# A change to a kernel

A Trainium2 kernel in raw Bass. Each change is traced through the code before it is run; then its result is given, and at the end why.

## The inputs

From the reference program:

~~~python
kernel_name = 'mk_adj_preln_d1_adj_r2_e95156'
_drawn_inputs = setup_inputs
def setup_inputs(seed: int=0):
    np.random.seed(seed)
    _w = jnp.asarray
    def _rec_inputs():
        import jax
        import jax.numpy as jnp
        _gk = jax.random.key(seed)
        x = -0.0005207 + 1.001 * jax.random.normal(jax.random.fold_in(_gk, 1), (4096, 128), jnp.float32)
        _w = (1.0 + jnp.arange(4096, dtype=jnp.float32)) ** (-0.5)
        _w = _w / _w.mean()
        _pij = jnp.clip(0.000488281 * _w[:, None] * _w[None, :], 0.0, 1.0)
        _a = jax.random.uniform(jax.random.fold_in(_gk, 2), (4096, 4096)) < _pij
        _a = jnp.logical_or(_a, jnp.eye(4096, dtype=bool))
        _af = _a.astype(jnp.float32)
        _af = _af * jax.random.uniform(jax.random.fold_in(_gk, 3), (4096, 4096), jnp.float32, 0.05, 1)
        adj = _af
        return (x, adj)
    x, adj = _rec_inputs()
    def _L0_gnn_setup():
        import jax, jax.numpy as jnp
        import numpy as np
        N = 4096
        D = 128
        L = 3
        def _cxin_conv(x, a, eps, W, b):
            ax = a @ x
            h = ax + (1.0 + eps[0]) * ax
            for i in range(L):
                h = jax.nn.relu(h @ W[i].T + b[i])
            return h
        key = jax.random.key(seed)
        ks = jax.random.split(key, 8)
        s = 1.0 / np.sqrt(D)
        return {'x1': jax.random.normal(ks[0], (N, D), jnp.float32), 'x2': jax.random.normal(ks[1], (N, D), jnp.float32), 'G1': jax.random.uniform(ks[2], (N, N), jnp.float32), 'G2': jax.random.uniform(ks[3], (N, N), jnp.float32), 'eps1': jnp.zeros((1,), jnp.float32), 'eps2': jnp.zeros((1,), jnp.float32), 'W1': jax.random.normal(ks[4], (L, D, D), jnp.float32) * s, 'b1': jnp.zeros((L, D), jnp.float32), 'W2': jax.random.normal(ks[5], (L, D, D), jnp.float32) * s, 'b2': jnp.zeros((L, D), jnp.float32), 'Wm': jax.random.normal(ks[6], (D, 2 * D), jnp.float32) * (1.0 / np.sqrt(2 * D)), 'bm': jnp.zeros((D,), jnp.float32)}
    _L0_gnn_all = _L0_gnn_setup()
    _L0_gnn_in = {k: v for k, v in _L0_gnn_all.items() if k in ('x2', 'eps1', 'eps2', 'W1', 'b1', 'W2', 'b2', 'Wm', 'bm')}
    del _L0_gnn_all
    return {'x': x, 'adj': adj, 'L0_gnn_x2': _L0_gnn_in['x2'], 'L0_gnn_eps1': _L0_gnn_in['eps1'], 'L0_gnn_eps2': _L0_gnn_in['eps2'], 'L0_gnn_W1': _L0_gnn_in['W1'], 'L0_gnn_b1': _L0_gnn_in['b1'], 'L0_gnn_W2': _L0_gnn_in['W2'], 'L0_gnn_b2': _L0_gnn_in['b2'], 'L0_gnn_Wm': _L0_gnn_in['Wm'], 'L0_gnn_bm': _L0_gnn_in['bm']}
def setup_inputs(seed=0):
    import zlib
    import numpy as np
    out = dict(_drawn_inputs(seed))
    spreads = {'L0_gnn_b1': (0.0, 0.1), 'L0_gnn_b2': (0.0, 0.1), 'L0_gnn_bm': (0.0, 0.1)}
    factors = {}
    for name, (base, spread) in spreads.items():
        noise = np.random.default_rng([zlib.crc32(name.encode()), seed]).standard_normal(out[name].shape)
        drawn = base * np.exp(spread * noise) if base else spread * noise
        out[name] = jnp.asarray(drawn.astype(out[name].dtype))
    for name, factor in factors.items():
        out[name] = (out[name] * factor).astype(out[name].dtype)
    return out
~~~

## The kernel

This version passes the check below.

~~~python
from contextlib import ExitStack
import concourse.bass as bass
from concourse import mybir
def gnn_layer_kernel(nc, adj_tiles, x_tiles, x2_tiles, x_t, w_t, bias_t, eps, out_t):
    F32 = mybir.dt.float32
    F32R = mybir.dt.float32r
    ALU = mybir.AluOpType
    ACT = mybir.ActivationFunctionType
    UNITS_ALL, P, UNIT_COLS = adj_tiles.shape
    D = x_t.shape[0]
    N = x_t.shape[1]
    CW = 512
    JB = UNIT_COLS // CW
    CHUNKS = N // CW
    U = UNITS_ALL // CHUNKS
    BLOCKS = N // P
    RING = 4
    LAYERS = 3
    STEPS = LAYERS + 1
    MATS = 2 * LAYERS + 2
    LN_EPS = 1e-5
    BRANCH_ORDER = (1, 0)
    FIRST_BRANCH = BRANCH_ORDER[0]
    assert U % RING == 0 and U == 8
    FINE_LOADS = 3
    FINE_SIGNALS = JB - 1
    X_SLOTS = 4
    WARM_UP = 12
    LAYER_AFTER = {1: 0, 3: 1, 5: 2}
    MERGE_AFTER = 6
    OPERAND_AFTER = {1: 0, 3: 1, 5: 2, 7: 3}
    LAST = CHUNKS - 1
    LAST_LAYER_AFTER = {0: 0, 1: 1, 2: 2}
    LAST_MERGE_AFTER = 3
    LAST_OPERAND_AFTER = {1: 0, 3: 1, 4: 2, 5: 3}
    SPLIT_FROM = 4
    ACT_QUARTERS, DVE_QUARTERS = (0, 2), (1, 3)
    QUARTERS = 4
    QUARTER = CW // QUARTERS
    with ExitStack() as ctx:
        def sb(name, shape, dt=F32):
            return ctx.enter_context(nc.sbuf_tensor(name, shape, dt))
        def bank(name):
            return ctx.enter_context(nc.psum_tensor(name, [P, CW], F32))
        def sem(name):
            return ctx.enter_context(nc.semaphore(name))
        adj_raw = sb("adj_raw", [P, RING, UNIT_COLS])
        adj_hi = sb("adj_hi", [P, RING, UNIT_COLS], F32R)
        adj_lo = sb("adj_lo", [P, RING, UNIT_COLS], F32R)
        feat_hi = sb("feat_hi", [P, 2, BLOCKS, D], F32R)
        feat_lo = sb("feat_lo", [P, 2, BLOCKS, D], F32R)
        x_rows = sb("x_rows", [P, X_SLOTS, JB, D])
        x2_rows = sb("x2_rows", [P, X_SLOTS, JB, D])
        stats = sb("stats", [P, JB, 6])
        mean_var = sb("mean_var", [P, JB, 2])
        var_eps = sb("var_eps", [P, JB])
        std = sb("std", [P, JB])
        rstd0 = sb("rstd0", [P, JB])
        newton = sb("newton", [P, JB])
        rstd = sb("rstd", [P, JB])
        shift = sb("shift", [P, JB])
        w_raw = sb("w_raw", [P, MATS, D])
        w_hi = sb("w_hi", [P, MATS, D], F32R)
        w_lo = sb("w_lo", [P, MATS, D], F32R)
        bias = sb("bias", [P, MATS - 1])
        eps_sb = sb("eps_sb", [P, 2])
        ax_scale = sb("ax_scale", [P, 2])
        root_of_zero = sb("root_of_zero", [P, 1])
        zeros = sb("zeros", [P, CW], mybir.dt.bfloat16)
        act_f = sb("act_f", [P, 2, CW])
        act_hi = sb("act_hi", [P, 2, CW], F32R)
        act_lo = sb("act_lo", [P, 2, CW], F32R)
        x_res = sb("x_res", [P, CW])
        y_sb = sb("y_sb", [P, CW])
        acc = [bank(f"acc{b}") for b in range(2)]
        hidden = [bank(f"hidden{b}") for b in range(2)]
        merged = bank("merged")
        hidden_quarter = [hidden[0], bank("hidden_quarter1"), hidden[1], bank("hidden_quarter3")]
        merged_pair = [merged, bank("merged_pair")]
        raw_loaded = [sem(f"raw_loaded{s}") for s in range(RING)]
        fine_loaded = [sem(f"fine_loaded{s}") for s in range(FINE_LOADS * FINE_SIGNALS)]
        x_loaded = [sem(f"x_loaded{s}") for s in range(X_SLOTS)]
        x2_loaded = [sem(f"x2_loaded{s}") for s in range(X_SLOTS)]
        w_loaded = sem("w_loaded")
        bias_loaded = sem("bias_loaded")
        eps_loaded = sem("eps_loaded")
        res_loaded = sem("res_loaded")
        out_stored = sem("out_stored")
        hi_made = sem("hi_made")
        lo_made = sem("lo_made")
        fine_hi_made = sem("fine_hi_made")
        fine_lo_made = sem("fine_lo_made")
        zeros_made = sem("zeros_made")
        unit_used = sem("unit_used")
        stats_step = sem("stats_step")
        var_made = sem("var_made")
        std_made = sem("std_made")
        rstd_made = sem("rstd_made")
        feat1_hi_made = sem("feat1_hi_made")
        relu_made = sem("relu_made")
        feat2_hi_made = sem("feat2_hi_made")
        feat1_lo_made = sem("feat1_lo_made")
        feat2_lo_made = sem("feat2_lo_made")
        w_hi_made = sem("w_hi_made")
        w_lo_made = sem("w_lo_made")
        scale_made = sem("scale_made")
        first_acc_done = sem("first_acc_done")
        hidden_done = [sem(f"hidden_done{b}") for b in range(2)]
        act_hi_made = [sem(f"act_hi_made{b}") for b in range(2)]
        act_f_made = [sem(f"act_f_made{b}") for b in range(2)]
        act_lo_made = [sem(f"act_lo_made{b}") for b in range(2)]
        merged_done = sem("merged_done")
        y_made = sem("y_made")
        quarter_f_made = [sem(f"quarter_f_made{q}") for q in range(QUARTERS)]
        quarter_done = [sem(f"quarter_done{q}") for q in range(QUARTERS)]
        pair_y_made = [sem(f"pair_y_made{p}") for p in range(2)]
        pair_stored = [sem(f"pair_stored{p}") for p in range(2)]
        def f32(ap):
            return ap.bitcast(F32)
        def quarter(q):
            return slice(q * QUARTER, (q + 1) * QUARTER)
        def pair(p):
            return slice(2 * p * QUARTER, 2 * (p + 1) * QUARTER)
        first, late = BRANCH_ORDER
        block = ctx.enter_context(nc.Block())
        @block.sync
        def _(sp):
            def load_unit(c, u):
                if not (isinstance(c, int) and c * U + u < RING):
                    sp.wait_ge(lo_made, c * U + (u + 1 - RING))
                sp.dma_start(adj_raw[:, u % RING, :], adj_tiles[c * U + u]).then_inc(raw_loaded[u % RING], 16)
            def load_x(u):
                if u >= X_SLOTS:
                    sp.wait_ge(feat1_lo_made, u + 1 - X_SLOTS)
                sp.dma_start(x_rows[:, u % X_SLOTS], x_tiles[u]).then_inc(x_loaded[u % X_SLOTS], 16)
            for u in range(U):
                load_x(u)
                if u >= X_SLOTS:
                    sp.wait_ge(feat2_lo_made, u + 1 - X_SLOTS)
                sp.dma_start(x2_rows[:, u % X_SLOTS], x2_tiles[u]).then_inc(x2_loaded[u % X_SLOTS], 16)
                if u < FINE_LOADS:
                    for j in range(JB):
                        cols = slice(j * CW, (j + 1) * CW)
                        done = fine_loaded[u * FINE_SIGNALS + j] if j < FINE_SIGNALS else raw_loaded[u]
                        sp.dma_start(adj_raw[:, u, cols], adj_tiles[u][:, cols]).then_inc(done, 16)
                else:
                    load_unit(0, u)
                if u == U - 2:
                    sp.dma_start(w_raw[:, :, :], w_t).then_inc(w_loaded, 16)
                    sp.dma_start(bias[:, :], bias_t).then_inc(bias_loaded, 16)
                    sp.dma_start(eps_sb[:, :], eps.partition_broadcast(P)).then_inc(eps_loaded, 16)
            with sp.Fori(1, CHUNKS) as c:
                for u in range(U):
                    load_unit(c, u)
            sp.wait_ge(pair_y_made[0], 1)
            sp.dma_start(out_t[:, N - CW:N - 2 * QUARTER], y_sb[:, pair(0)]).then_inc(pair_stored[0], 16)
            sp.wait_ge(pair_stored[0], 16)
            sp.wait_ge(pair_stored[1], 16)
        @block.gpsimd
        def _(pool):
            for u in range(U):
                rows = slice(u * JB, (u + 1) * JB)
                pool.wait_ge(x2_loaded[u % X_SLOTS], 16 * (u // X_SLOTS + 1))
                pool.wait_ge(feat2_hi_made, u + 1)
                nc.gpsimd.tensor_tensor(feat_lo[:, 1, rows, :], x2_rows[:, u % X_SLOTS], f32(feat_hi[:, 1, rows, :]),
                                        ALU.subtract).then_inc(feat2_lo_made, 1)
                pool.wait_ge(feat1_hi_made, u + 1)
                pool.wait_ge(relu_made, u + 1)
                nc.gpsimd.tensor_tensor(feat_lo[:, 0, rows, :], x_rows[:, u % X_SLOTS], f32(feat_hi[:, 0, rows, :]),
                                        ALU.subtract).then_inc(feat1_lo_made, 1)
            pool.wait_ge(w_loaded, 16)
            nc.gpsimd.tensor_copy(w_hi[:, :, :], w_raw[:, :, :]).then_inc(w_hi_made, 1)
            pool.wait_ge(w_hi_made, 1)
            nc.gpsimd.tensor_tensor(w_lo[:, :, :], w_raw[:, :, :], f32(w_hi[:, :, :]),
                                    ALU.subtract).then_inc(w_lo_made, 1)
            pool.dma_start(x_res[:, :], x_t[:, 0:CW]).then_inc(res_loaded, 16)
            with pool.Fori(0, CHUNKS - 1) as c:
                pool.wait_ge(y_made, c + 1)
                pool.dma_start(out_t[:, bass.ds(c * CW, CW)], y_sb[:, :]).then_inc(out_stored, 16)
                pool.wait_ge(out_stored, 16 * (c + 1))
                pool.dma_start(x_res[:, :], x_t[:, bass.ds(c * CW + CW, CW)]).then_inc(res_loaded, 16)
            pool.wait_ge(out_stored, 16 * (CHUNKS - 1))
        @block.scalar
        def _(act):
            def high_of_unit(c, u):
                act.wait_ge(raw_loaded[u % RING], 16 * (c * (U // RING) + (u // RING + 1)))
                if not (isinstance(c, int) and c * U + u < RING):
                    act.wait_ge(unit_used, c * U + (u + 1 - RING))
                nc.scalar.activation(adj_hi[:, u % RING, :], adj_raw[:, u % RING, :], ACT.Copy).then_inc(hi_made, 1)
            def source(m, k, b):
                if k > 0:
                    act.wait_ge(hidden_done[b], m * LAYERS + k)
                    return hidden[b], dict(func=ACT.Relu, bias=bias[:, b * LAYERS + k - 1:b * LAYERS + k])
                if b == FIRST_BRANCH:
                    act.wait_ge(first_acc_done, m + 1)
                else:
                    act.wait_ge(unit_used, m * U + U)
                return acc[b], dict(func=ACT.Identity, scale=ax_scale[:, b:b + 1])
            def branch_operand(m, k, b):
                src, how = source(m, k, b)
                nc.scalar.activation(act_hi[:, b, :], src[:, :], **how).then_inc(act_hi_made[b], 1)
                nc.scalar.activation(act_f[:, b, :], src[:, :], **how).then_inc(act_f_made[b], 1)
            def operand(m, k):
                for b in BRANCH_ORDER:
                    branch_operand(m, k, b)
            def fine_high(u, j):
                slot, cols = u % RING, slice(j * CW, (j + 1) * CW)
                last = j == FINE_SIGNALS
                if u < FINE_LOADS and not last:
                    act.wait_ge(fine_loaded[u * FINE_SIGNALS + j], 16)
                else:
                    act.wait_ge(raw_loaded[slot], 16 * (u // RING + 1))
                if u >= RING:
                    act.wait_ge(unit_used, u + 1 - RING)
                nc.scalar.activation(adj_hi[:, slot, cols], adj_raw[:, slot, cols], ACT.Copy).then_inc(
                    hi_made if last else fine_hi_made, 1)
            def high_of_x2(u):
                act.wait_ge(x2_loaded[u % X_SLOTS], 16 * (u // X_SLOTS + 1))
                nc.scalar.activation(feat_hi[:, 1, u * JB:(u + 1) * JB, :], x2_rows[:, u % X_SLOTS],
                                     ACT.Copy).then_inc(feat2_hi_made, 1)
            def std_of_x(u):
                act.wait_ge(var_made, u + 1)
                nc.scalar.activation(std[:, :], var_eps[:, :], ACT.Sqrt).then_inc(std_made, 1)
            def rectify(u):
                act.wait_ge(rstd_made, u + 1)
                for j in range(JB):
                    xs = x_rows[:, u % X_SLOTS, j, :]
                    last = nc.scalar.activation(xs, xs, ACT.Relu, bias=shift[:, j:j + 1], scale=rstd[:, j:j + 1])
                last.then_inc(relu_made, 1)
                act.wait_ge(relu_made, u + 1)
                nc.scalar.activation(feat_hi[:, 0, u * JB:(u + 1) * JB, :], x_rows[:, u % X_SLOTS],
                                     ACT.Copy).then_inc(feat1_hi_made, 1)
            act.wait_ge(zeros_made, 1)
            nc.scalar.activation(root_of_zero[:, :], zeros[:, 0:1], ACT.Sqrt)
            for u in range(U):
                high_of_x2(u)
                std_of_x(u)
                for j in range(JB):
                    fine_high(u, j)
                rectify(u)
            act.wait_ge(bias_loaded, 16)
            act.wait_ge(scale_made, 1)
            with act.Fori(1, LAST) as c:
                for u in range(U):
                    high_of_unit(c, u)
                    if u in OPERAND_AFTER:
                        operand(c - 1, OPERAND_AFTER[u])
            for u in range(U):
                high_of_unit(LAST, u)
                if u in LAST_OPERAND_AFTER:
                    operand(LAST - 1, LAST_OPERAND_AFTER[u])
            for k in range(STEPS):
                branch_operand(LAST, k, first)
            act.wait_ge(unit_used, CHUNKS * U)
            for q in range(QUARTERS):
                nc.scalar.activation(act_f[:, late, quarter(q)], acc[late][:, quarter(q)], ACT.Identity,
                                     scale=ax_scale[:, late:late + 1]).then_inc(quarter_f_made[q], 1)
            for l in range(LAYERS):
                for q in ACT_QUARTERS:
                    act.wait_ge(quarter_done[q], l + 1)
                    nc.scalar.activation(act_f[:, late, quarter(q)], hidden_quarter[q][:, 0:QUARTER], ACT.Relu,
                                         bias=bias[:, late * LAYERS + l:late * LAYERS + l + 1]).then_inc(
                                             quarter_f_made[q], 1)
            act.wait_ge(pair_y_made[1], 1)
            act.dma_start(out_t[:, N - 2 * QUARTER:N], y_sb[:, pair(1)]).then_inc(pair_stored[1], 16)
            act.wait_ge(pair_stored[1], 16)
        @block.vector
        def _(dve):
            chain = [0]
            def step(ins):
                chain[0] += 1
                ins.then_inc(stats_step, 1)
                dve.wait_ge(stats_step, chain[0])
            def low_of_unit(c, u):
                dve.wait_ge(raw_loaded[u % RING], 16 * (c * (U // RING) + (u // RING + 1)))
                dve.wait_ge(hi_made, c * U + (u + 1))
                if not (isinstance(c, int) and c * U + u < RING):
                    dve.wait_ge(unit_used, c * U + (u + 1 - RING))
                nc.vector.tensor_tensor(adj_lo[:, u % RING, :], adj_raw[:, u % RING, :], f32(adj_hi[:, u % RING, :]),
                                        ALU.subtract).then_inc(lo_made, 1)
            def low_of_branch(m, k, b):
                dve.wait_ge(act_hi_made[b], m * STEPS + (k + 1))
                dve.wait_ge(act_f_made[b], m * STEPS + (k + 1))
                nc.vector.tensor_tensor(act_lo[:, b, :], act_f[:, b, :], f32(act_hi[:, b, :]),
                                        ALU.subtract).then_inc(act_lo_made[b], 1)
            def low_of_operand(m, k):
                for b in BRANCH_ORDER:
                    low_of_branch(m, k, b)
            def result(m):
                dve.wait_ge(merged_done, m + 1)
                dve.wait_ge(res_loaded, 16 * (m + 1))
                nc.vector.scalar_tensor_tensor(y_sb[:, :], merged[:, :], bias[:, MATS - 2:MATS - 1], x_res[:, :],
                                               ALU.add, ALU.add).then_inc(y_made, 1)
            def variances(u):
                dve.wait_ge(x_loaded[u % X_SLOTS], 16 * (u // X_SLOTS + 1))
                for j in range(JB):
                    last = nc.vector.bn_stats(stats[:, j, :], x_rows[:, u % X_SLOTS, j, :])
                step(last)
                for j in range(JB):
                    last = nc.vector.bn_aggr(mean_var[:, j, :], stats[:, j, :])
                step(last)
                nc.vector.tensor_scalar(var_eps[:, :], mean_var[:, :, 1], LN_EPS, None, ALU.add).then_inc(var_made, 1)
            def scale_and_shift(u):
                r0, nt = rstd0[:, :], newton[:, :]
                dve.wait_ge(std_made, u + 1)
                step(nc.vector.reciprocal(r0, std[:, :]))
                step(nc.vector.tensor_tensor(nt, r0, r0, ALU.mult))
                step(nc.vector.scalar_tensor_tensor(nt, nt, -0.5, var_eps[:, :], ALU.mult, ALU.mult))
                step(nc.vector.scalar_tensor_tensor(rstd[:, :], nt, 1.5, r0, ALU.add, ALU.mult))
                nc.vector.scalar_tensor_tensor(shift[:, :], mean_var[:, :, 0], -1.0, rstd[:, :],
                                               ALU.mult, ALU.mult).then_inc(rstd_made, 1)
            def fine_low(u, j):
                slot, cols = u % RING, slice(j * CW, (j + 1) * CW)
                last = j == FINE_SIGNALS
                if u < FINE_LOADS and not last:
                    dve.wait_ge(fine_loaded[u * FINE_SIGNALS + j], 16)
                else:
                    dve.wait_ge(raw_loaded[slot], 16 * (u // RING + 1))
                if last:
                    dve.wait_ge(hi_made, u + 1)
                else:
                    dve.wait_ge(fine_hi_made, u * FINE_SIGNALS + j + 1)
                if u >= RING:
                    dve.wait_ge(unit_used, u + 1 - RING)
                nc.vector.tensor_tensor(adj_lo[:, slot, cols], adj_raw[:, slot, cols], f32(adj_hi[:, slot, cols]),
                                        ALU.subtract).then_inc(lo_made if last else fine_lo_made, 1)
            nc.vector.memset(zeros[:, :], 0.0).then_inc(zeros_made, 1)
            for u in range(U):
                variances(u)
                scale_and_shift(u)
                for j in range(JB):
                    fine_low(u, j)
            dve.wait_ge(eps_loaded, 16)
            dve.wait_ge(bias_loaded, 16)
            nc.vector.tensor_scalar(ax_scale[:, :], eps_sb[:, :], 1.0, 1.0, ALU.add, ALU.add).then_inc(scale_made, 1)
            with dve.Fori(1, LAST) as c:
                for u in range(U):
                    low_of_unit(c, u)
                    if u in OPERAND_AFTER:
                        low_of_operand(c - 1, OPERAND_AFTER[u])
                result(c - 1)
            for u in range(U):
                low_of_unit(LAST, u)
                if u in LAST_OPERAND_AFTER:
                    low_of_operand(LAST - 1, LAST_OPERAND_AFTER[u])
            result(LAST - 1)
            for k in range(STEPS):
                low_of_branch(LAST, k, first)
            for l in range(LAYERS):
                for q in DVE_QUARTERS:
                    dve.wait_ge(quarter_done[q], l + 1)
                    nc.vector.tensor_scalar(act_f[:, late, quarter(q)], hidden_quarter[q][:, 0:QUARTER],
                                            bias[:, late * LAYERS + l:late * LAYERS + l + 1], 0.0,
                                            ALU.add, ALU.max).then_inc(quarter_f_made[q], 1)
            dve.wait_ge(res_loaded, 16 * CHUNKS)
            for p in range(2):
                for q in (2 * p, 2 * p + 1):
                    dve.wait_ge(quarter_done[q], LAYERS + 1)
                nc.vector.scalar_tensor_tensor(y_sb[:, pair(p)], merged_pair[p][:, 0:2 * QUARTER],
                                               bias[:, MATS - 2:MATS - 1], x_res[:, pair(p)],
                                               ALU.add, ALU.add).then_inc(pair_y_made[p], 1)
        @block.tensor
        def _(pe):
            def product(out, lhs_hi, lhs_lo, rhs_hi, rhs_lo, start, stop, lo_ready):
                nc.tensor.matmul(out, lhs_lo, rhs_hi, start=start, stop=False)
                nc.tensor.matmul(out, lhs_hi, rhs_hi, start=False, stop=False)
                if lo_ready is not None:
                    pe.wait_ge(*lo_ready)
                return nc.tensor.matmul(out, lhs_hi, rhs_lo, start=False, stop=stop)
            def columns(u, j):
                return u % RING, slice(j * CW, (j + 1) * CW)
            def first_aggregate(u, b):
                fine = b == FIRST_BRANCH
                pe.wait_ge(feat2_hi_made if b else feat1_hi_made, u + 1)
                if not fine:
                    pe.wait_ge(hi_made, u + 1)
                for j in range(JB):
                    if fine and j < FINE_SIGNALS:
                        pe.wait_ge(fine_hi_made, u * FINE_SIGNALS + j + 1)
                    elif fine:
                        pe.wait_ge(hi_made, u + 1)
                    s, cols = columns(u, j)
                    nc.tensor.matmul(acc[b][:, :], feat_hi[:, b, u * JB + j, :], adj_hi[:, s, cols],
                                     start=(u == 0 and j == 0), stop=False)
                pe.wait_ge(feat2_lo_made if b else feat1_lo_made, u + 1)
                for j in range(JB):
                    s, cols = columns(u, j)
                    nc.tensor.matmul(acc[b][:, :], feat_lo[:, b, u * JB + j, :], adj_hi[:, s, cols],
                                     start=False, stop=False)
                if not fine:
                    pe.wait_ge(lo_made, u + 1)
                for j in range(JB):
                    if fine and j < FINE_SIGNALS:
                        pe.wait_ge(fine_lo_made, u * FINE_SIGNALS + j + 1)
                    elif fine:
                        pe.wait_ge(lo_made, u + 1)
                    s, cols = columns(u, j)
                    last = nc.tensor.matmul(acc[b][:, :], feat_hi[:, b, u * JB + j, :], adj_lo[:, s, cols],
                                            start=False, stop=(u == U - 1 and j == JB - 1))
                signal(u, b, last)
            def aggregate(c, u, b):
                if u == 0:
                    pe.wait_ge(act_f_made[b], (c - 1) * STEPS + 1)
                pe.wait_ge(hi_made, c * U + (u + 1))
                for j in range(JB):
                    s, cols = columns(u, j)
                    last = product(acc[b][:, :], feat_hi[:, b, u * JB + j, :], feat_lo[:, b, u * JB + j, :],
                                   adj_hi[:, s, cols], adj_lo[:, s, cols],
                                   start=(u == 0 and j == 0), stop=(u == U - 1 and j == JB - 1),
                                   lo_ready=(lo_made, c * U + (u + 1)) if j == 0 else None)
                signal(u, b, last)
            def signal(u, b, last):
                if b != FIRST_BRANCH:
                    last.then_inc(unit_used, 1)
                elif u == U - 1:
                    last.then_inc(first_acc_done, 1)
            def branch_layer(m, l, b):
                w = b * LAYERS + l
                pe.wait_ge(act_hi_made[b], m * STEPS + (l + 1))
                pe.wait_ge(act_f_made[b], m * STEPS + (l + 1))
                product(hidden[b][:, :], w_hi[:, w, :], w_lo[:, w, :], act_hi[:, b, :], act_lo[:, b, :],
                        start=True, stop=True,
                        lo_ready=(act_lo_made[b], m * STEPS + (l + 1))).then_inc(hidden_done[b], 1)
            def layer(m, l):
                if l == 0:
                    pe.wait_ge(w_hi_made, 1)
                    pe.wait_ge(w_lo_made, 1)
                for b in BRANCH_ORDER:
                    branch_layer(m, l, b)
            def merge(m):
                for b in BRANCH_ORDER:
                    w = 2 * LAYERS + b
                    pe.wait_ge(act_hi_made[b], m * STEPS + STEPS)
                    last = product(merged[:, :], w_hi[:, w, :], w_lo[:, w, :], act_hi[:, b, :], act_lo[:, b, :],
                                   start=(b == BRANCH_ORDER[0]), stop=(b == BRANCH_ORDER[1]), lo_ready=(act_lo_made[b], m * STEPS + STEPS))
                last.then_inc(merged_done, 1)
            def last_merge_of_first():
                w, ready = 2 * LAYERS + first, LAST * STEPS + STEPS
                pe.wait_ge(act_hi_made[first], ready)
                for p in range(2):
                    product(merged_pair[p][:, 0:2 * QUARTER], w_hi[:, w, :], w_lo[:, w, :], act_hi[:, first, pair(p)],
                            act_lo[:, first, pair(p)], start=True, stop=False,
                            lo_ready=(act_lo_made[first], ready) if p == 0 else None)
            def quarter_layer(l, q):
                pe.wait_ge(quarter_f_made[q], l + 1)
                nc.tensor.matmul(hidden_quarter[q][:, 0:QUARTER], w_raw[:, late * LAYERS + l, :],
                                 act_f[:, late, quarter(q)], start=True, stop=True).then_inc(quarter_done[q], 1)
            def quarter_merge(q):
                pe.wait_ge(quarter_f_made[q], LAYERS + 1)
                at = (q % 2) * QUARTER
                nc.tensor.matmul(merged_pair[q // 2][:, at:at + QUARTER], w_raw[:, 2 * LAYERS + late, :],
                                 act_f[:, late, quarter(q)], start=False, stop=(q % 2 == 1)).then_inc(quarter_done[q], 1)
            pe.wait_ge(zeros_made, 1)
            for _ in range(WARM_UP):
                nc.tensor.matmul(merged[:, :], zeros[:, 0:P], zeros[:, :], start=True, stop=True)
            for u in range(U):
                for b in BRANCH_ORDER:
                    first_aggregate(u, b)
            with pe.Fori(1, LAST) as c:
                for u in range(U):
                    for b in BRANCH_ORDER:
                        aggregate(c, u, b)
                    if u in LAYER_AFTER:
                        layer(c - 1, LAYER_AFTER[u])
                    if u == MERGE_AFTER:
                        merge(c - 1)
            for u in range(SPLIT_FROM):
                for b in BRANCH_ORDER:
                    aggregate(LAST, u, b)
                if u in LAST_LAYER_AFTER:
                    layer(LAST - 1, LAST_LAYER_AFTER[u])
                if u == LAST_MERGE_AFTER:
                    merge(LAST - 1)
            for u in range(SPLIT_FROM, U):
                aggregate(LAST, u, first)
            for u in range(SPLIT_FROM, U):
                aggregate(LAST, u, late)
                if u < U - 1:
                    branch_layer(LAST, u - SPLIT_FROM, first)
            last_merge_of_first()
            for l in range(LAYERS):
                for q in range(QUARTERS):
                    quarter_layer(l, q)
            for q in range(QUARTERS):
                quarter_merge(q)
def kernel(x, adj, L0_gnn_x2, L0_gnn_eps1, L0_gnn_eps2, L0_gnn_W1, L0_gnn_b1, L0_gnn_W2, L0_gnn_b2, L0_gnn_Wm,
           L0_gnn_bm):
    import numpy as np
    import concourse.bacc as bacc
    from concourse import mybir
    from concourse.bass_utils import run_bass_kernel_spmd
    P, CW, JB = 128, 512, 4
    x, adj, x2 = np.asarray(x), np.asarray(adj), np.asarray(L0_gnn_x2)
    n, d = x.shape
    units = n // (P * JB)
    def rows(a):
        return np.ascontiguousarray(a.reshape(units, JB, P, d).transpose(0, 2, 1, 3))
    adj_tiles = adj.reshape(n // CW, CW, units, JB, P).transpose(0, 2, 4, 3, 1)
    ins = {
        "adj_tiles": adj_tiles.reshape(n // CW * units, P, JB * CW),
        "x_tiles": rows(x),
        "x2_tiles": rows(x2),
        "x_t": x.T,
        "w_t": np.concatenate([np.asarray(L0_gnn_W1).transpose(2, 0, 1), np.asarray(L0_gnn_W2).transpose(2, 0, 1),
                               np.asarray(L0_gnn_Wm).reshape(d, 2, d).transpose(2, 1, 0)], axis=1),
        "bias_t": np.concatenate([np.asarray(L0_gnn_b1), np.asarray(L0_gnn_b2),
                                  np.asarray(L0_gnn_bm).reshape(1, d)]).T,
        "eps": np.concatenate([np.asarray(L0_gnn_eps1), np.asarray(L0_gnn_eps2)]),
    }
    ins = {k: np.ascontiguousarray(v) for k, v in ins.items()}
    nc = bacc.Bacc("TRN2", target_bir_lowering=False, num_devices=1)
    aps = {k: nc.dram_tensor(k, v.shape, mybir.dt.from_np(v.dtype), kind="ExternalInput").ap() for k, v in ins.items()}
    out_t = nc.dram_tensor("out_t", (d, n), mybir.dt.float32, kind="ExternalOutput").ap()
    gnn_layer_kernel(nc, out_t=out_t, **aps)
    r = run_bass_kernel_spmd(nc, [ins], core_ids=[0])
    return r.results[0]["out_t"].T
~~~

## The check

Each version is built for the chip and then run in the instruction-level simulator with its race detector on. The run must end, and the outputs must be finite and agree with the reference within bounds. A version can fail by a data race, a semaphore race, a deadlock, NaN or inf, wrong values, a read of memory that it has not written, or a refusal by the build. The simulator fills memory that was never written with NaN and refuses most reads of bytes that still belong to an earlier tile. The race detector takes semaphore waits and drains, with what follows from them, as order. Queue order serves between TensorE's matmuls and transposes, except in the row-tile case below; on another engine it does not order a compute instruction's write after an earlier compute instruction's read, whatever the distance. It also counts as data races, when nothing orders them, two engines on one PSUM bank and 32-partition quadrant, reads included; two matmuls from different row tiles of one tiling mode into one bank and quadrant; and two Pool instructions in which different Q7 cores both read or both write the same 16 partitions, the cores being counted from each operand's start partition. A wait on an engine's compute instruction covers its earlier compute instructions. Most reads of SBUF or PSUM bytes last written under another tensor's name are refused, padding included.

## Change 1, to the kernel above

~~~diff
--- before.py
+++ after.py
@@ -22,13 +22,21 @@
     BRANCH_ORDER = (1, 0)
     FIRST_BRANCH = BRANCH_ORDER[0]
     assert U % RING == 0 and U == 8
-    FINE_LOADS = 3
+    FINE_LOADS = 2
     FINE_SIGNALS = JB - 1
     X_SLOTS = 4
-    WARM_UP = 12
+    WARM_UP = 15
+    FILLERS = 2
+    OPENING = [(u, c) for u in range(U - 2) for c in range(2)]
+    OPENING += [(u, c) for c in range(2) for u in (U - 2, U - 1)]
+    USED_AFTER = [OPENING.index((U - 1, c)) + 1 for c in range(2)]
+    TURN = 2
     LAYER_AFTER = {1: 0, 3: 1, 5: 2}
     MERGE_AFTER = 6
     OPERAND_AFTER = {1: 0, 3: 1, 5: 2, 7: 3}
+    TURN_LAYER_AFTER = {0: (0, 2), 2: (1, 0), 3: (1, 1), 4: (1, 2)}
+    TURN_MERGE_AFTER = {1: 0, 5: 1}
+    TURN_OPERAND_AFTER = {3: (0, 2), 4: (0, 3), 5: (1, 0), 6: (1, 1), 7: (1, 2)}
     LAST = CHUNKS - 1
     LAST_LAYER_AFTER = {0: 0, 1: 1, 2: 2}
     LAST_MERGE_AFTER = 3
@@ -75,7 +83,8 @@
         acc = [bank(f"acc{b}") for b in range(2)]
         hidden = [bank(f"hidden{b}") for b in range(2)]
         merged = bank("merged")
-        hidden_quarter = [hidden[0], bank("hidden_quarter1"), hidden[1], bank("hidden_quarter3")]
+        second_acc = [bank(f"second_acc{b}") for b in range(2)]
+        hidden_quarter = [hidden[0], second_acc[0], hidden[1], second_acc[1]]
         merged_pair = [merged, bank("merged_pair")]
         raw_loaded = [sem(f"raw_loaded{s}") for s in range(RING)]
         fine_loaded = [sem(f"fine_loaded{s}") for s in range(FINE_LOADS * FINE_SIGNALS)]
@@ -126,30 +135,34 @@
         @block.sync
         def _(sp):
             def load_unit(c, u):
-                if not (isinstance(c, int) and c * U + u < RING):
-                    sp.wait_ge(lo_made, c * U + (u + 1 - RING))
+                sp.wait_ge(lo_made, c * U + (u + 1 - RING))
                 sp.dma_start(adj_raw[:, u % RING, :], adj_tiles[c * U + u]).then_inc(raw_loaded[u % RING], 16)
             def load_x(u):
                 if u >= X_SLOTS:
                     sp.wait_ge(feat1_lo_made, u + 1 - X_SLOTS)
                 sp.dma_start(x_rows[:, u % X_SLOTS], x_tiles[u]).then_inc(x_loaded[u % X_SLOTS], 16)
-            for u in range(U):
-                load_x(u)
+            def load_x2(u):
                 if u >= X_SLOTS:
                     sp.wait_ge(feat2_lo_made, u + 1 - X_SLOTS)
                 sp.dma_start(x2_rows[:, u % X_SLOTS], x2_tiles[u]).then_inc(x2_loaded[u % X_SLOTS], 16)
-                if u < FINE_LOADS:
+            for s, (u, c) in enumerate(OPENING):
+                if c == 0:
+                    load_x2(u)
+                    load_x(u)
+                if s < FINE_LOADS:
                     for j in range(JB):
                         cols = slice(j * CW, (j + 1) * CW)
-                        done = fine_loaded[u * FINE_SIGNALS + j] if j < FINE_SIGNALS else raw_loaded[u]
-                        sp.dma_start(adj_raw[:, u, cols], adj_tiles[u][:, cols]).then_inc(done, 16)
+                        done = fine_loaded[s * FINE_SIGNALS + j] if j < FINE_SIGNALS else raw_loaded[s]
+                        sp.dma_start(adj_raw[:, s, cols], adj_tiles[c * U + u][:, cols]).then_inc(done, 16)
                 else:
-                    load_unit(0, u)
-                if u == U - 2:
+                    if s >= RING:
+                        sp.wait_ge(lo_made, s + 1 - RING)
+                    sp.dma_start(adj_raw[:, s % RING, :], adj_tiles[c * U + u]).then_inc(raw_loaded[s % RING], 16)
+                if s == len(OPENING) - 4:
                     sp.dma_start(w_raw[:, :, :], w_t).then_inc(w_loaded, 16)
                     sp.dma_start(bias[:, :], bias_t).then_inc(bias_loaded, 16)
                     sp.dma_start(eps_sb[:, :], eps.partition_broadcast(P)).then_inc(eps_loaded, 16)
-            with sp.Fori(1, CHUNKS) as c:
+            with sp.Fori(TURN, CHUNKS) as c:
                 for u in range(U):
                     load_unit(c, u)
             sp.wait_ge(pair_y_made[0], 1)
@@ -168,11 +181,6 @@
                 pool.wait_ge(relu_made, u + 1)
                 nc.gpsimd.tensor_tensor(feat_lo[:, 0, rows, :], x_rows[:, u % X_SLOTS], f32(feat_hi[:, 0, rows, :]),
                                         ALU.subtract).then_inc(feat1_lo_made, 1)
-            pool.wait_ge(w_loaded, 16)
-            nc.gpsimd.tensor_copy(w_hi[:, :, :], w_raw[:, :, :]).then_inc(w_hi_made, 1)
-            pool.wait_ge(w_hi_made, 1)
-            nc.gpsimd.tensor_tensor(w_lo[:, :, :], w_raw[:, :, :], f32(w_hi[:, :, :]),
-                                    ALU.subtract).then_inc(w_lo_made, 1)
             pool.dma_start(x_res[:, :], x_t[:, 0:CW]).then_inc(res_loaded, 16)
             with pool.Fori(0, CHUNKS - 1) as c:
                 pool.wait_ge(y_made, c + 1)
@@ -184,8 +192,7 @@
         def _(act):
             def high_of_unit(c, u):
                 act.wait_ge(raw_loaded[u % RING], 16 * (c * (U // RING) + (u // RING + 1)))
-                if not (isinstance(c, int) and c * U + u < RING):
-                    act.wait_ge(unit_used, c * U + (u + 1 - RING))
+                act.wait_ge(unit_used, c * U + (u + 1 - RING))
                 nc.scalar.activation(adj_hi[:, u % RING, :], adj_raw[:, u % RING, :], ACT.Copy).then_inc(hi_made, 1)
             def source(m, k, b):
                 if k > 0:
@@ -194,8 +201,10 @@
                 if b == FIRST_BRANCH:
                     act.wait_ge(first_acc_done, m + 1)
                 else:
-                    act.wait_ge(unit_used, m * U + U)
-                return acc[b], dict(func=ACT.Identity, scale=ax_scale[:, b:b + 1])
+                    act.wait_ge(unit_used, USED_AFTER[m] if isinstance(m, int) and m < TURN else m * U + U)
+                if isinstance(m, int) and m == 1:
+                    act.wait_ge(merged_done, 1)
+                return (second_acc if isinstance(m, int) and m == 1 else acc)[b], dict(func=ACT.Identity, scale=ax_scale[:, b:b + 1])
             def branch_operand(m, k, b):
                 src, how = source(m, k, b)
                 nc.scalar.activation(act_hi[:, b, :], src[:, :], **how).then_inc(act_hi_made[b], 1)
@@ -203,17 +212,20 @@
             def operand(m, k):
                 for b in BRANCH_ORDER:
                     branch_operand(m, k, b)
-            def fine_high(u, j):
-                slot, cols = u % RING, slice(j * CW, (j + 1) * CW)
-                last = j == FINE_SIGNALS
-                if u < FINE_LOADS and not last:
-                    act.wait_ge(fine_loaded[u * FINE_SIGNALS + j], 16)
-                else:
-                    act.wait_ge(raw_loaded[slot], 16 * (u // RING + 1))
-                if u >= RING:
-                    act.wait_ge(unit_used, u + 1 - RING)
-                nc.scalar.activation(adj_hi[:, slot, cols], adj_raw[:, slot, cols], ACT.Copy).then_inc(
+            def fine_high(s, j):
+                cols, last = slice(j * CW, (j + 1) * CW), j == FINE_SIGNALS
+                act.wait_ge(raw_loaded[s] if last else fine_loaded[s * FINE_SIGNALS + j], 16)
+                nc.scalar.activation(adj_hi[:, s, cols], adj_raw[:, s, cols], ACT.Copy).then_inc(
                     hi_made if last else fine_hi_made, 1)
+            def high_of_opening(s):
+                if s < FINE_LOADS:
+                    for j in range(JB):
+                        fine_high(s, j)
+                    return
+                act.wait_ge(raw_loaded[s % RING], 16 * (s // RING + 1))
+                if s >= RING:
+                    act.wait_ge(unit_used, s + 1 - RING)
+                nc.scalar.activation(adj_hi[:, s % RING, :], adj_raw[:, s % RING, :], ACT.Copy).then_inc(hi_made, 1)
             def high_of_x2(u):
                 act.wait_ge(x2_loaded[u % X_SLOTS], 16 * (u // X_SLOTS + 1))
                 nc.scalar.activation(feat_hi[:, 1, u * JB:(u + 1) * JB, :], x2_rows[:, u % X_SLOTS],
@@ -232,15 +244,34 @@
                                      ACT.Copy).then_inc(feat1_hi_made, 1)
             act.wait_ge(zeros_made, 1)
             nc.scalar.activation(root_of_zero[:, :], zeros[:, 0:1], ACT.Sqrt)
-            for u in range(U):
+            for u in range(U - 2):
                 high_of_x2(u)
                 std_of_x(u)
-                for j in range(JB):
-                    fine_high(u, j)
+                high_of_opening(2 * u)
+                high_of_opening(2 * u + 1)
                 rectify(u)
+            for u in (U - 2, U - 1):
+                high_of_x2(u)
+                std_of_x(u)
+                high_of_opening(OPENING.index((u, 0)))
+                rectify(u)
+            for u in (U - 2, U - 1):
+                high_of_opening(OPENING.index((u, 1)))
+            act.wait_ge(w_loaded, 16)
+            nc.scalar.activation(w_hi[:, :, :], w_raw[:, :, :], ACT.Copy).then_inc(w_hi_made, 1)
             act.wait_ge(bias_loaded, 16)
             act.wait_ge(scale_made, 1)
-            with act.Fori(1, LAST) as c:
+            branch_operand(0, 0, first)
+            high_of_unit(TURN, 0)
+            branch_operand(0, 0, late)
+            high_of_unit(TURN, 1)
+            operand(0, 1)
+            for u in range(2, U):
+                high_of_unit(TURN, u)
+                if u in TURN_OPERAND_AFTER:
+                    operand(*TURN_OPERAND_AFTER[u])
+            operand(1, STEPS - 1)
+            with act.Fori(TURN + 1, LAST) as c:
                 for u in range(U):
                     high_of_unit(c, u)
                     if u in OPERAND_AFTER:
@@ -274,8 +305,7 @@
             def low_of_unit(c, u):
                 dve.wait_ge(raw_loaded[u % RING], 16 * (c * (U // RING) + (u // RING + 1)))
                 dve.wait_ge(hi_made, c * U + (u + 1))
-                if not (isinstance(c, int) and c * U + u < RING):
-                    dve.wait_ge(unit_used, c * U + (u + 1 - RING))
+                dve.wait_ge(unit_used, c * U + (u + 1 - RING))
                 nc.vector.tensor_tensor(adj_lo[:, u % RING, :], adj_raw[:, u % RING, :], f32(adj_hi[:, u % RING, :]),
                                         ALU.subtract).then_inc(lo_made, 1)
             def low_of_branch(m, k, b):
@@ -309,31 +339,58 @@
                 step(nc.vector.scalar_tensor_tensor(rstd[:, :], nt, 1.5, r0, ALU.add, ALU.mult))
                 nc.vector.scalar_tensor_tensor(shift[:, :], mean_var[:, :, 0], -1.0, rstd[:, :],
                                                ALU.mult, ALU.mult).then_inc(rstd_made, 1)
-            def fine_low(u, j):
-                slot, cols = u % RING, slice(j * CW, (j + 1) * CW)
-                last = j == FINE_SIGNALS
-                if u < FINE_LOADS and not last:
-                    dve.wait_ge(fine_loaded[u * FINE_SIGNALS + j], 16)
+            def fine_low(s, j):
+                cols, last = slice(j * CW, (j + 1) * CW), j == FINE_SIGNALS
+                dve.wait_ge(raw_loaded[s] if last else fine_loaded[s * FINE_SIGNALS + j], 16)
+                if last:
+                    dve.wait_ge(hi_made, s + 1)
                 else:
-                    dve.wait_ge(raw_loaded[slot], 16 * (u // RING + 1))
-                if last:
-                    dve.wait_ge(hi_made, u + 1)
-                else:
-                    dve.wait_ge(fine_hi_made, u * FINE_SIGNALS + j + 1)
-                if u >= RING:
-                    dve.wait_ge(unit_used, u + 1 - RING)
-                nc.vector.tensor_tensor(adj_lo[:, slot, cols], adj_raw[:, slot, cols], f32(adj_hi[:, slot, cols]),
+                    dve.wait_ge(fine_hi_made, s * FINE_SIGNALS + j + 1)
+                nc.vector.tensor_tensor(adj_lo[:, s, cols], adj_raw[:, s, cols], f32(adj_hi[:, s, cols]),
                                         ALU.subtract).then_inc(lo_made if last else fine_lo_made, 1)
+            def low_of_opening(s):
+                if s < FINE_LOADS:
+                    for j in range(JB):
+                        fine_low(s, j)
+                    return
+                dve.wait_ge(raw_loaded[s % RING], 16 * (s // RING + 1))
+                dve.wait_ge(hi_made, s + 1)
+                if s >= RING:
+                    dve.wait_ge(unit_used, s + 1 - RING)
+                nc.vector.tensor_tensor(adj_lo[:, s % RING, :], adj_raw[:, s % RING, :], f32(adj_hi[:, s % RING, :]),
+                                        ALU.subtract).then_inc(lo_made, 1)
             nc.vector.memset(zeros[:, :], 0.0).then_inc(zeros_made, 1)
-            for u in range(U):
+            for u in range(U - 2):
                 variances(u)
                 scale_and_shift(u)
-                for j in range(JB):
-                    fine_low(u, j)
+                low_of_opening(2 * u)
+                low_of_opening(2 * u + 1)
+            for u in (U - 2, U - 1):
+                variances(u)
+                scale_and_shift(u)
+                low_of_opening(OPENING.index((u, 0)))
+            for u in (U - 2, U - 1):
+                low_of_opening(OPENING.index((u, 1)))
+            dve.wait_ge(w_hi_made, 1)
+            nc.vector.tensor_tensor(w_lo[:, :, :], w_raw[:, :, :], f32(w_hi[:, :, :]),
+                                    ALU.subtract).then_inc(w_lo_made, 1)
             dve.wait_ge(eps_loaded, 16)
             dve.wait_ge(bias_loaded, 16)
             nc.vector.tensor_scalar(ax_scale[:, :], eps_sb[:, :], 1.0, 1.0, ALU.add, ALU.add).then_inc(scale_made, 1)
-            with dve.Fori(1, LAST) as c:
+            low_of_branch(0, 0, first)
+            low_of_unit(TURN, 0)
+            low_of_branch(0, 0, late)
+            low_of_unit(TURN, 1)
+            low_of_operand(0, 1)
+            for u in range(2, U):
+                low_of_unit(TURN, u)
+                if u in TURN_OPERAND_AFTER:
+                    if TURN_OPERAND_AFTER[u] == (1, 0):
+                        result(0)
+                    low_of_operand(*TURN_OPERAND_AFTER[u])
+            low_of_operand(1, STEPS - 1)
+            result(1)
+            with dve.Fori(TURN + 1, LAST) as c:
                 for u in range(U):
                     low_of_unit(c, u)
                     if u in OPERAND_AFTER:
@@ -367,40 +424,57 @@
                 if lo_ready is not None:
                     pe.wait_ge(*lo_ready)
                 return nc.tensor.matmul(out, lhs_hi, rhs_lo, start=False, stop=stop)
+            def idle_products(n):
+                for _ in range(n):
+                    nc.tensor.matmul(merged[:, :], zeros[:, 0:P], zeros[:, :], start=True, stop=True)
             def columns(u, j):
                 return u % RING, slice(j * CW, (j + 1) * CW)
-            def first_aggregate(u, b):
-                fine = b == FIRST_BRANCH
+            def opening_bank(c, b):
+                return (second_acc if c else acc)[b]
+            def fine_aggregate(s, b):
+                u, c = OPENING[s]
+                out = opening_bank(c, b)
                 pe.wait_ge(feat2_hi_made if b else feat1_hi_made, u + 1)
-                if not fine:
-                    pe.wait_ge(hi_made, u + 1)
-                for j in range(JB):
-                    if fine and j < FINE_SIGNALS:
-                        pe.wait_ge(fine_hi_made, u * FINE_SIGNALS + j + 1)
-                    elif fine:
-                        pe.wait_ge(hi_made, u + 1)
-                    s, cols = columns(u, j)
-                    nc.tensor.matmul(acc[b][:, :], feat_hi[:, b, u * JB + j, :], adj_hi[:, s, cols],
+                for j in range(JB):
+                    if j < FINE_SIGNALS:
+                        pe.wait_ge(fine_hi_made, s * FINE_SIGNALS + j + 1)
+                    else:
+                        pe.wait_ge(hi_made, s + 1)
+                    slot, cols = columns(s, j)
+                    nc.tensor.matmul(out[:, :], feat_hi[:, b, u * JB + j, :], adj_hi[:, slot, cols],
                                      start=(u == 0 and j == 0), stop=False)
+                    if s == 0 and b == first:
+                        idle_products(FILLERS)
+                for j in range(JB):
+                    if j < FINE_SIGNALS:
+                        pe.wait_ge(fine_lo_made, s * FINE_SIGNALS + j + 1)
+                    else:
+                        pe.wait_ge(lo_made, s + 1)
+                    slot, cols = columns(s, j)
+                    nc.tensor.matmul(out[:, :], feat_hi[:, b, u * JB + j, :], adj_lo[:, slot, cols],
+                                     start=False, stop=False)
                 pe.wait_ge(feat2_lo_made if b else feat1_lo_made, u + 1)
                 for j in range(JB):
-                    s, cols = columns(u, j)
-                    nc.tensor.matmul(acc[b][:, :], feat_lo[:, b, u * JB + j, :], adj_hi[:, s, cols],
-                                     start=False, stop=False)
-                if not fine:
-                    pe.wait_ge(lo_made, u + 1)
-                for j in range(JB):
-                    if fine and j < FINE_SIGNALS:
-                        pe.wait_ge(fine_lo_made, u * FINE_SIGNALS + j + 1)
-                    elif fine:
-                        pe.wait_ge(lo_made, u + 1)
-                    s, cols = columns(u, j)
-                    last = nc.tensor.matmul(acc[b][:, :], feat_hi[:, b, u * JB + j, :], adj_lo[:, s, cols],
-                                            start=False, stop=(u == U - 1 and j == JB - 1))
+                    slot, cols = columns(s, j)
+                    last = nc.tensor.matmul(out[:, :], feat_lo[:, b, u * JB + j, :], adj_hi[:, slot, cols],
+                                            start=False, stop=False)
+                signal(u, b, last)
+            def opening_aggregate(s, b):
+                u, c = OPENING[s]
+                out = opening_bank(c, b)
+                pe.wait_ge(hi_made, s + 1)
+                pe.wait_ge(feat2_hi_made if b else feat1_hi_made, u + 1)
+                pe.wait_ge(feat2_lo_made if b else feat1_lo_made, u + 1)
+                for j in range(JB):
+                    slot, cols = columns(s, j)
+                    last = product(out[:, :], feat_hi[:, b, u * JB + j, :], feat_lo[:, b, u * JB + j, :],
+                                   adj_hi[:, slot, cols], adj_lo[:, slot, cols],
+                                   start=False, stop=(u == U - 1 and j == JB - 1),
+                                   lo_ready=(lo_made, s + 1) if j == 0 else None)
                 signal(u, b, last)
             def aggregate(c, u, b):
                 if u == 0:
-                    pe.wait_ge(act_f_made[b], (c - 1) * STEPS + 1)
+                    pe.wait_ge(act_f_made[b], 1 if isinstance(c, int) and c == TURN else (c - 1) * STEPS + 1)
                 pe.wait_ge(hi_made, c * U + (u + 1))
                 for j in range(JB):
                     s, cols = columns(u, j)
@@ -422,7 +496,7 @@
                         start=True, stop=True,
                         lo_ready=(act_lo_made[b], m * STEPS + (l + 1))).then_inc(hidden_done[b], 1)
             def layer(m, l):
-                if l == 0:
+                if isinstance(m, int) and m == 0 and l == 0:
                     pe.wait_ge(w_hi_made, 1)
                     pe.wait_ge(w_lo_made, 1)
                 for b in BRANCH_ORDER:
@@ -451,12 +525,24 @@
                 nc.tensor.matmul(merged_pair[q // 2][:, at:at + QUARTER], w_raw[:, 2 * LAYERS + late, :],
                                  act_f[:, late, quarter(q)], start=False, stop=(q % 2 == 1)).then_inc(quarter_done[q], 1)
             pe.wait_ge(zeros_made, 1)
-            for _ in range(WARM_UP):
-                nc.tensor.matmul(merged[:, :], zeros[:, 0:P], zeros[:, :], start=True, stop=True)
+            idle_products(WARM_UP)
+            for s in range(0, len(OPENING), 2):
+                for b in BRANCH_ORDER:
+                    for at in (s, s + 1):
+                        if at < FINE_LOADS:
+                            fine_aggregate(at, b)
+                        else:
+                            opening_aggregate(at, b)
+                    if s == len(OPENING) - 2:
+                        layer(0, 0 if b == first else 1)
             for u in range(U):
                 for b in BRANCH_ORDER:
-                    first_aggregate(u, b)
-            with pe.Fori(1, LAST) as c:
+                    aggregate(TURN, u, b)
+                if u in TURN_LAYER_AFTER:
+                    layer(*TURN_LAYER_AFTER[u])
+                if u in TURN_MERGE_AFTER:
+                    merge(TURN_MERGE_AFTER[u])
+            with pe.Fori(TURN + 1, LAST) as c:
                 for u in range(U):
                     for b in BRANCH_ORDER:
                         aggregate(c, u, b)
~~~

### Trace

1. Diff inventory.
- Constants: `FINE_LOADS` 2, `WARM_UP` 15, `FILLERS`, `OPENING`, `USED_AFTER`, `TURN`, and the turn tables.
- PSUM: `second_acc[0..1]` replaces `hidden_quarter1` and `hidden_quarter3`, and is aliased into `hidden_quarter`.
- Sync: chunks 0 and 1 load in `OPENING` order, then `Fori(2, 8)`.
- Pool: the weight split is removed.
- Scalar: opening highs, `w_hi`, an unrolled chunk 2, a new `source`.
- Vector: matching lows, `w_lo`, `result(0)` and `result(1)`.
- Tensor: fillers, `fine_aggregate`, `opening_aggregate`, an unrolled chunk 2, loops from 3.

2. Constants by hand, with U=8, RING=4, CHUNKS=8. `OPENING` gives s=2u+c for u=0..5, then s=12 (6,0), 13 (7,0), 14 (6,1), 15 (7,1). `USED_AFTER` = [14, 16]. PSUM: acc 2, hidden 2, merged 1, second_acc 2, merged_pair 1, so 8 banks, exactly the eight that the Trainium skill's PSUM page states. SBUF is unchanged.

3. Loads. Slots 0 and 1 arrive in column pieces: `fine_loaded` has 6 entries with indices 0..5, and `raw_loaded[s]` takes the last piece. For s=4, `lo_made` >= 1 guards slot 0. DVE raises it after reading all pieces, having waited for every ACT piece through `fine_hi_made` and `hi_made`. At s=12 the wait is `lo_made` >= 9. `Fori` at c=2, u=0 waits for 13, which is unit 12 in slot 0. `raw_loaded[0]` then expects 16*5=80: loads s=0,4,8,12,16. The counts agree. Each slot has one load in flight, so no partial DMA increments mix.

4. Could x loading block? s=8 (u=4) needs `feat2_lo_made` and `feat1_lo_made` >= 1; s=13 (u=7) needs >= 4. Pool supplies these from u=0..3, already loaded. The order x2 then x matters to no wait.

5. Ring reuse under paired PE order: b=1 for s, s+1, then b=0 for s, s+1. Only b=0 increments `unit_used`, so value s+1 means both branches finished with unit s. High of s=4 waits for 1, s=12 for 9, s=15 for 12. The last needs unit 11 (u=5), whose `rectify(5)` precedes it on ACT. There is no cycle. adj_hi also has DVE as a reader; PE waited on `lo_made` before the increment, which covers that read.

6. Does each opening group start once? `fine_aggregate` runs only for s=0 and 1, both u=0, so `start=True` falls once in acc[b] and once in second_acc[b]. `opening_aggregate` uses False and stops at u=7. The fillers write merged, a different bank, so the has_written bits of open groups survive. All three products are present in the fine version, with `feat*_lo_made` waited before the feat_lo pass.

7. Statistics buffers. `shift` and `rstd` for u+1 are written after `std_made` >= u+2, which ACT raises after `rectify(u)`. mean_var is rewritten after a `step` on bn_stats, and that wait covers the earlier shift read on DVE. The split tail u=6,7 retains this order.

8. Weight split. The removed Pool waits were `w_loaded` and `w_hi_made`. ACT now has `act.wait_ge(w_loaded, 16)` and DVE has `dve.wait_ge(w_hi_made, 1)`, which carries the DMA order to w_raw. PE calls `layer(0, 0)` with integers, so the condition holds and both weight waits are emitted; later w_raw reads in `quarter_layer` inherit them. ACT Copy into F32R is the same form as adj_hi; SBUF is legal for both engines.

9. End of opening. `first_acc_done` rises at s=13 (chunk 0) and s=15 (chunk 1). ACT reads acc[1] at >= 1 and acc[0] at `unit_used` >= 14; PE is then writing second_acc only. PE's `layer(0,0)` after (14,1),(15,1) needs act_lo[0], which follows low (2,0) on DVE; that requires `unit_used` >= 13, already 14. `operand(0,1)` follows high (2,1), needing 14. `layer(0,1)` then gets its operands before high (2,2), which needs 15. No cycle here.

10. Chunk 2, PE against ACT and DVE:
- u=0: `layer(0,2)` needs operand (0,2) after high (2,3), `unit_used` >= 16: available.
- u=1: `merge(0)` needs (0,3) after high (2,4), >= 17: unit 16 used.
- u=2: `layer(1,0)` needs (1,0) after high (2,5), >= 18, and `merged_done` >= 1: both available.
- u=3: `layer(1,1)` needs (1,1) after high (2,6), >= 19.
- u=4: `layer(1,2)` needs (1,2) after high (2,7), >= 20.
- u=5: `merge(1)` needs (1,3), after high (2,7) only.
All are met by work already ahead on PE. DVE's `result(0)` needs `merge(0)`, at u=1, before low (1,0).

11. Could chunk 1's operand overwrite act_hi, act_f or act_lo while `merge(0)` reads? `act.wait_ge(merged_done, 1)` closes it for ACT; DVE follows through `act_hi_made`. For m=2, `first_acc_done` >= 3 comes from unit (2,7), after `merge(1)` at u=5. Between layers, `hidden_done[b]` covers PE's reads, and DVE's through the lo wait.

12. Could `merge(1)` overwrite merged during `result(0)`? PE already waited for `act_lo_made` >= 5 in `layer(1,0)`, and that subtraction follows `result(0)` on DVE. For `merge(2)`, the lows of chunk 2's operands follow `result(1)`. Ordered, bank conflict included.

13. acc reuse: chunk 2 at u=0 waits for `act_f_made[b]` >= 1, after both ACT reads of acc[b]. Chunk 1 lives in second_acc, so 5 is not needed. Chunk 3 waits for 9, which is (2,0). Register m picks acc. At the end second_acc serves quarters 1 and 3; its last ACT reads preceded `act_f_made` >= 5, awaited by PE, and `start=True` overwrites.

14. Tail counts. Results run 0, 1, then 2..5 in the loop, then 6: seven `y_made`, matching Pool's seven trips. `result(1)` waits for `res_loaded` 32, issued after the store of y_sb completes. `hidden_done` m*3+k and `act_hi_made` m*4+k+1 stay in order through chunks 0, 1, 2.

15. Weighing. Every changed bank, slot and count closes, and the interleaved chunk 2 schedule has no circular wait. The riskiest new access is ACT's overwrite of act_hi for chunk 1 beside `merge(0)`, closed by `act.wait_ge(merged_done, 1)`. The forecast is a pass.

Verdict before the run: it passes the check (chance of passing: 92 in 100).

### Result

The version passed the check. It also gave the right result on a Trainium2 chip.

## Why change 1 passed

A near version failed with a data race:

~~~text
RaceCondition: Single-core race (core 0)
WRITE(rstd) without proper synchronization with prior op READ(rstd) which is Activation instruction #68, but this WRITE is only synchronized with Activation instructions through #66.
Prior Instruction I-398 : ACT Activation wait:S[rstd_made]>=7 out=[dt.float32@x_rows_set+1024:[[2048, 128], [1, 128]]] in=[dt.float32@x_rows_set+1024:[[2048, 128], [1, 128]], dt.float32@shift_set:[[4, 128], [1, 1]], dt.float32@rstd_set:[[4, 128], [1, 1]], 0] func=ActivationFunctionType.Relu 
[cut]
~~~

From that version to this one:

~~~diff
--- before.py
+++ after.py
@@ -255,5 +255,4 @@
                 std_of_x(u)
                 high_of_opening(OPENING.index((u, 0)))
-            for u in (U - 2, U - 1):
                 rectify(u)
             for u in (U - 2, U - 1):
~~~

The easiest place to break is the single-buffered `rstd` and `shift`, which ACT reads in `rectify` and DVE rewrites for the next group. DVE's guard is `dve.wait_ge(std_made, u + 1)` in `scale_and_shift`. That wait protects the earlier readers only if ACT issues `std_of_x(u + 1)` after `rectify(u)`, because a wait on an engine's compute instruction covers that engine's earlier compute instructions (the stated check rule).

The passing tail calls `rectify(u)` inside the first loop, so `std_made` reaches 8 only after `rectify(6)`, and DVE's rewrite for group 7 is ordered.

The near version had a separate `for u in (U - 2, U - 1):` before `rectify(u)`. ACT then ran `std_of_x(7)` before `rectify(6)`, so `std_made` >= 8 said nothing about the relu reads of group 6. The message fits: the prior reader waits for `rstd_made` >= 7, its data is at `x_rows_set+1024`, which is slot 2 (6 % 4) and j=0, and the unsynchronized operation is a write of `rstd`. The write is likely `rstd[:, :]` in `scale_and_shift(7)`; the message does not print it. `shift` has the same exposure, not run separately. The first kernel was protected by calling `rectify(u)` at the end of every trip.

The trace in hindsight. The forecast was right. Step 7 decided it: `std_made` >= u+2 is raised after `rectify(u)`, and the tail keeps that order. It is exactly what the near version lost.

Step 9 has one false phrase, "PE is then writing second_acc only". With `first_acc_done` at 1, PE may still be writing acc[0] for s=12 and s=13, since ACT's last high guarantees only `unit_used` >= 12. With `unit_used` at 14, PE may also write hidden[1] in `layer(0, 0)`. Neither is the acc bank ACT reads at that point, so the conclusion stands. The other numbers recount correctly. The pass agrees with the trace that chunk 2 has no circular wait.

To carry over. When a loop over groups is split or reordered on one engine, check each single-buffered statistic: the signal that lets the other engine rewrite it must still be issued after the last read of the previous group.
